# A change to a kernel

A Trainium2 kernel in Tile for eight cores. Each change is traced through the code before it is run; then its result is given, and at the end why.

## The reference

~~~python
import numpy as np
import jax
import jax.numpy as jnp
def _softmax(x, axis=-1):
    return jax.nn.softmax(x, axis=axis)
def _gelu(x):
    return jax.nn.gelu(x, approximate=True)
def _silu(x):
    return jax.nn.silu(x)
def _sigmoid(x):
    return jax.nn.sigmoid(x)
def _layernorm(x, axis=-1, eps=1e-05):
    m = jnp.mean(x, axis=axis, keepdims=True)
    v = jnp.var(x, axis=axis, keepdims=True)
    return (x - m) / jnp.sqrt(v + eps)
def _scatter_add(tgt, idx, src, axis=0):
    return tgt.at[idx].add(src)
def _segment_sum(src, seg, n):
    return jax.ops.segment_sum(src, seg, n)
kernel_name = 'mk_seq_preln_d1_jaxref_r4_71f852'
def setup_float32(seed: int=0):
    np.random.seed(seed)
    _w = jnp.asarray
    def _L0_attn_setup():
        import jax, jax.numpy as jnp
        import numpy as np
        D_MODEL = 256
        N_HEADS = 16
        D_K = D_MODEL // N_HEADS
        SEQ = 1024
        BATCH = 2
        LOCAL_WINDOW = 128
        SCALE = 1.0 / float(np.sqrt(D_K))
        INIT = 1.0 / float(np.sqrt(D_MODEL))
        def _local_mask(seq_len: int) -> jnp.ndarray:
            i = jnp.arange(seq_len)[:, None]
            j = jnp.arange(seq_len)[None, :]
            return (j <= i) & (j >= i - LOCAL_WINDOW)
        key = jax.random.key(0)
        ks = jax.random.split(key, 9)
        mk = lambda k: jax.random.normal(k, (D_MODEL, D_MODEL), dtype=jnp.float32) * INIT
        return {'x': jax.random.normal(ks[0], (BATCH, SEQ, D_MODEL), dtype=jnp.float32), 'Wq': mk(ks[1]), 'bq': jnp.zeros((D_MODEL,), jnp.float32), 'Wk': mk(ks[2]), 'bk': jnp.zeros((D_MODEL,), jnp.float32), 'Wv': mk(ks[3]), 'bv': jnp.zeros((D_MODEL,), jnp.float32), 'Wo': mk(ks[4]), 'bo': jnp.zeros((D_MODEL,), jnp.float32)}
    _L0_attn_in = _L0_attn_setup()
    def _L0_ffn_setup():
        import jax, jax.numpy as jnp
        import numpy as np
        key = jax.random.key(0)
        kx, kw = jax.random.split(key)
        x = jax.random.normal(kx, (32, 1024, 256), dtype=jnp.float32)
        weight = jax.random.normal(kw, (256, 256), dtype=jnp.float32) * 0.01
        return {'x': x, 'weight': weight}
    _L0_ffn_in = _L0_ffn_setup()
    _d = {'L0_attn_x': _L0_attn_in['x'], 'L0_attn_Wq': _L0_attn_in['Wq'], 'L0_attn_bq': _L0_attn_in['bq'], 'L0_attn_Wk': _L0_attn_in['Wk'], 'L0_attn_bk': _L0_attn_in['bk'], 'L0_attn_Wv': _L0_attn_in['Wv'], 'L0_attn_bv': _L0_attn_in['bv'], 'L0_attn_Wo': _L0_attn_in['Wo'], 'L0_attn_bo': _L0_attn_in['bo'], 'L0_ffn_weight': _L0_ffn_in['weight']}
    _x0 = _d['L0_attn_x']
    _d['L0_attn_x'] = jax.random.normal(jax.random.fold_in(jax.random.key(0), 1), (8, 1024, 256), dtype=_x0.dtype)
    del _x0
    return _d
def reference_float32(L0_attn_x, L0_attn_Wq, L0_attn_bq, L0_attn_Wk, L0_attn_bk, L0_attn_Wv, L0_attn_bv, L0_attn_Wo, L0_attn_bo, L0_ffn_weight):
    def _L0_attn_ref(x, Wq, bq, Wk, bk, Wv, bv, Wo, bo):
        import jax, jax.numpy as jnp
        import numpy as np
        D_MODEL = 256
        N_HEADS = 16
        D_K = D_MODEL // N_HEADS
        SEQ = 1024
        BATCH = 2
        LOCAL_WINDOW = 128
        SCALE = 1.0 / float(np.sqrt(D_K))
        INIT = 1.0 / float(np.sqrt(D_MODEL))
        def _local_mask(seq_len: int) -> jnp.ndarray:
            i = jnp.arange(seq_len)[:, None]
            j = jnp.arange(seq_len)[None, :]
            return (j <= i) & (j >= i - LOCAL_WINDOW)
        B, S, _ = x.shape
        q = (x @ Wq.T + bq).reshape(B, S, N_HEADS, D_K)
        k = (x @ Wk.T + bk).reshape(B, S, N_HEADS, D_K)
        v = (x @ Wv.T + bv).reshape(B, S, N_HEADS, D_K)
        scores = jnp.einsum('bqhd,bkhd->bhqk', q, k) * SCALE
        mask = _local_mask(S)[None, None]
        scores = jnp.where(mask, scores, jnp.float32(-10000.0))
        attn = jax.nn.softmax(scores, axis=-1) + jnp.float32(1e-09)
        ctx = jnp.einsum('bhqk,bkhd->bqhd', attn, v).reshape(B, S, D_MODEL)
        return ctx @ Wo.T + bo
    def _L0_ffn_ref(x, weight):
        import jax, jax.numpy as jnp
        import numpy as np
        b_weight = jnp.sign(weight)
        return jnp.einsum('bsi,oi->bso', x, b_weight)
    x = L0_attn_x
    x = x + _L0_attn_ref(_layernorm(x, axis=-1), L0_attn_Wq, L0_attn_bq, L0_attn_Wk, L0_attn_bk, L0_attn_Wv, L0_attn_bv, L0_attn_Wo, L0_attn_bo)
    x = x + _L0_ffn_ref(_layernorm(x, axis=-1), L0_ffn_weight)
    return x
_drawn_inputs = setup_float32
def setup_float32(seed=0):
    import zlib
    import numpy as np
    out = dict(_drawn_inputs(seed))
    spreads = {'L0_attn_bq': (0.0, 0.539),
     'L0_attn_bk': (0.0, 0.8),
     'L0_attn_bv': (0.0, 0.1),
     'L0_attn_bo': (0.0, 0.1)}
    factors = {}
    for name, (base, spread) in spreads.items():
        noise = np.random.default_rng([zlib.crc32(name.encode()), seed]).standard_normal(out[name].shape)
        drawn = base * np.exp(spread * noise) if base else spread * noise
        out[name] = jnp.asarray(drawn.astype(out[name].dtype))
    for name, factor in factors.items():
        out[name] = (out[name] * factor).astype(out[name].dtype)
    return out
def setup_inputs():
    return {k: jnp.asarray(v).astype(jnp.bfloat16) for k, v in setup_float32(0).items()}
def reference(**inputs):
    out = reference_float32(**{k: v.astype(jnp.float32) for k, v in inputs.items()})
    return jax.tree.map(lambda v: v.astype(jnp.bfloat16), out)
~~~

## The kernel

This version passes the check below.

~~~python
import contextlib
from concourse import mybir, bass
import concourse.tile as tile
from concourse.libnrt import (
    TRN2_NUM_CORES_PER_NODE,
    PhysicalAddress,
    get_dma_mask_from_physical,
    logical_to_physical_core_id,
)
from concourse.kernels.custom_comms.operand import DstId, remote_transfer
F32 = mybir.dt.float32
BF16 = mybir.dt.bfloat16
ALU = mybir.AluOpType
ACTF = mybir.ActivationFunctionType
AX = mybir.AxisListType
PS = bass.MemoryType.PSUM
S = 1024
D = 256
H = 16
NT = 8
EPS_LN = 1e-5
EPS_ATT = 1e-9
SCALE = 0.25
CHUNKS = [(0, 2), (2, 2), (4, 2), (6, 1), (7, 1)]
LAG = 3
R_MIN = 1e25
R_MAX = 1e25
NWARM = 12
NHOT = 1
SWITCH = 2
HOT = {0: 1, 1: 1, 2: 3, 3: 3, 4: 3}
def input_shard_spec():
    return {"L0_attn_x": (("core_a", "core_b", "hbm"), None, None)}
def kernel(tc, ins, outs):
    nc = tc.nc
    x = ins["L0_attn_x"]
    out = outs[0]
    pid = nc.sync.partition_id()
    with (
        tc.sbuf_pool(name="const", bufs=1) as cp,
        tc.sbuf_pool(name="work", bufs=2) as wp,
        tc.tile_pool(name="ps_s", bufs=2, space=PS) as ps_s,
        tc.tile_pool(name="ps_c", bufs=2, space=PS) as ps_c,
        tc.tile_pool(name="ps_m", bufs=2, space=PS) as ps_m,
    ):
        x_sb = cp.tile([128, NT, D], BF16, name="x_sb")
        xr = x[0].rearrange("(t p) d -> p t d", p=128)
        wsrc = {"q": "L0_attn_Wq", "k": "L0_attn_Wk", "v": "L0_attn_Wv", "o": "L0_attn_Wo", "f": "L0_ffn_weight"}
        w_sb = {n: cp.tile([128, 2, D], BF16, name=f"w{n}_sb") for n in wsrc}
        def loadw(eng, n):
            eng.dma_start(out=w_sb[n][:], in_=ins[wsrc[n]].rearrange("(c p) i -> p c i", p=128))
        junk = cp.tile([128, 256], BF16, name="junk")
        nc.vector.memset(junk[:], 0.0)
        brows = {n: cp.tile([128, D], BF16, name=f"b{n}row") for n in "qkv"}
        for n in "kqv":
            nc.vector.memset(brows[n][:], 0.0)
        bo = cp.tile([2, D], BF16, name="bo")
        def loadb(n):
            nc.sync.dma_start(out=brows[n][0:1], in_=ins[f"L0_attn_b{n}"].rearrange("(o d) -> o d", o=1))
        nc.sync.dma_start(out=x_sb[:, 0:2], in_=xr[:, 0:2])
        loadw(nc.scalar, "q")
        loadw(nc.scalar, "k")
        nc.sync.dma_start(out=x_sb[:, 2:4], in_=xr[:, 2:4])
        loadb("q")
        loadb("k")
        loadw(nc.sync, "v")
        nc.sync.dma_start(out=x_sb[:, 4:8], in_=xr[:, 4:8])
        loadw(nc.sync, "o")
        loadb("v")
        nc.sync.dma_start(out=bo[:], in_=ins["L0_attn_bo"].rearrange("(o d) -> o d", o=1).broadcast_to([2, D]))
        loadw(nc.sync, "f")
        prs = [cp.tile([128, 2, 2, 256], BF16, name=f"pr{i}") for i in range(6)]
        prl = [cp.tile([128, 2, 2, 2, 128], BF16, name=f"prl{i}") for i in range(2)]
        nc.scalar.preload_act_table_set("natural_log_exp_and_others")
        eps_c = cp.tile([128, 1], F32, name="eps_c")
        nc.vector.memset(eps_c[:], EPS_LN)
        ident = cp.tile([128, 128], BF16, name="ident")
        nc.gpsimd.memset(ident[:], 1.0)
        nc.gpsimd.affine_select(out=ident[:], in_=ident[:], pattern=[[-1, 128]], compare_op=ALU.is_equal,
                                fill=0.0, base=0, channel_multiplier=1)
        hm = cp.tile([128, 2], F32, name="hm")
        nc.vector.memset(hm[:, 0:1], 0.0)
        for r in range(4):
            nc.vector.memset(hm[32 * r:32 * r + 16, 0:1], 1.0)
        nc.vector.tensor_scalar(out=hm[:, 1:2], in0=hm[:, 0:1], scalar1=-1.0, scalar2=1.0, op0=ALU.mult, op1=ALU.add)
        ones_r = cp.tile([128, 256], BF16, name="ones_r")
        nc.vector.memset(ones_r[:], 1.0)
        nsel = cp.tile([2, 1], F32, name="nsel")
        nc.vector.memset(nsel[:], -1.0)
        nc.vector.memset(nsel[0:1, :], 0.0)
        ones_c = cp.tile([128, 1], BF16, name="ones_c")
        nc.vector.memset(ones_c[:], 1.0)
        xn = cp.tile([128, NT, D], BF16, name="xn")
        xnT = cp.tile([128, 2, S], BF16, name="xnT")
        st = cp.tile([128, NT, 6], F32, name="st1")
        mv = cp.tile([128, NT, 2], F32, name="mv1")
        rs = cp.tile([128, NT], F32, name="rs1")
        def ln_stats(src, t0, n, st, mv):
            for t in range(t0, t0 + n):
                nc.vector.bn_stats(out=st[:, t], in_=src(t))
                nc.vector.bn_aggr(out=mv[:, t], in_=st[:, t])
        def ln_rstd(t0, n, mv, rs):
            lg = wp.tile([128, n], F32, name="lg", tag=f"lg{n}")
            nc.scalar.activation(out=lg[:], in_=mv[:, t0:t0 + n, 1], func=ACTF.Ln, bias=eps_c[:], scale=1.0)
            nc.scalar.activation(out=rs[:, t0:t0 + n], in_=lg[:], func=ACTF.Exp, scale=-0.5)
        def ln_norm(src, dst, t, mv, rs):
            nc.vector.tensor_scalar(out=dst(t), in0=src(t), scalar1=mv[:, t, 0:1], scalar2=rs[:, t:t + 1],
                                    op0=ALU.subtract, op1=ALU.mult)
        xs_ = lambda t: x_sb[:, t]
        xn_ = lambda t: xn[:, t]
        wT = {}
        w_src = dict(w_sb)
        def make_wT(n, eng=None):
            t = cp.tile([128, 2, D], BF16, name=f"w{n}T")
            p = ps_m.tile([128, 2, D], BF16, name="pmb", tag="pm")
            for ic in range(2):
                for oc in range(2):
                    nc.tensor.transpose(p[:, ic, oc * 128:(oc + 1) * 128],
                                        w_src[n][:, oc, ic * 128:(ic + 1) * 128], ident[:])
            if eng is None:
                nc.scalar.copy(out=t[:], in_=p[:])
            else:
                eng.tensor_copy(t[:], p[:])
            wT[n] = t
        qT = cp.tile([128, 2, S], BF16, name="qT")
        kraw = cp.tile([128, 4, 2, 256], BF16, name="kraw")
        kTz = cp.tile([128, 2, 16, 2, 64], BF16, name="kTz")
        vbd = cp.tile([128, 16, 8, 34], BF16, name="vbd")
        bcolb = cp.tile([128, 2], BF16, name="bcolb")
        def ph_stats(p):
            ln_stats(xs_, 2 * p, 2, st, mv)
        def ph_rstd(p):
            ln_rstd(2 * p, 2, mv, rs)
        def ph_norm(p):
            for t in (2 * p, 2 * p + 1):
                ln_norm(xs_, xn_, t, mv, rs)
        def ph_T(p):
            ps = ps_m.tile([128, 2, D], BF16, name="pmb", tag="pm")
            for t in (2 * p, 2 * p + 1):
                for ic in range(2):
                    nc.tensor.transpose(ps[:, ic, (t - 2 * p) * 128:(t - 2 * p + 1) * 128],
                                        xn[:, t, ic * 128:(ic + 1) * 128], ident[:])
            nc.scalar.copy(out=xnT[:, :, p * 256:(p + 1) * 256], in_=ps[:])
        def proj(n, p):
            ps = ps_m.tile([128, 2, 256], F32, name="pm", tag="pm")
            for oc in range(2):
                for ic in range(2):
                    nc.tensor.matmul(ps[:, oc], wT[n][:, ic, oc * 128:(oc + 1) * 128],
                                     xnT[:, ic, p * 256:(p + 1) * 256], start=ic == 0, stop=False)
                nc.tensor.matmul(ps[:, oc], brows[n][:, oc * 128:(oc + 1) * 128], ones_r[:],
                                 start=False, stop=True)
            return ps
        def ph_q(p):
            nc.scalar.copy(out=qT[:, :, p * 256:(p + 1) * 256], in_=proj("q", p)[:])
        def ph_k(p):
            nc.scalar.copy(out=kraw[:, p], in_=proj("k", p)[:])
        def ph_kmask(p):
            for s in range(2):
                nc.vector.tensor_scalar(out=kTz[:, :, 4 * p:4 * p + 4, s, :],
                                        in0=kraw[:, p].rearrange("p o (k c) -> p o k c", c=64),
                                        scalar1=hm[:, s:s + 1], scalar2=None, op0=ALU.mult)
        def ph_v(p):
            ps = ps_m.tile([128, 4, 128], F32, name="pm", tag="pm")
            for kk in range(4):
                kap = 4 * p + kk
                for ic in range(2):
                    for s in range(2):
                        rhs = wT["v"][:, ic].rearrange("p (a s d) -> p a s d", s=2, d=16)[:, :, s, :]
                        nc.tensor.matmul(ps[64 * s:64 * s + 64, kk].rearrange("p (a d) -> p a d", d=16),
                                         xnT[:, ic, kap * 64:kap * 64 + 64], rhs, start=ic == 0, stop=ic == 1,
                                         skip_group_check=True)
            pv_ = ps[:].rearrange("p k (a d) -> p k a d", d=16)
            for s in range(2):
                dst = vbd[64 * s:64 * s + 64, 4 * p:4 * p + 4, :, 17 * s:17 * s + 16]
                if p >= 2:
                    nc.scalar.copy(out=dst, in_=pv_[64 * s:64 * s + 64])
                else:
                    nc.vector.tensor_copy(dst, pv_[64 * s:64 * s + 64])
        stack = contextlib.ExitStack()
        stack.enter_context(tc.manual_schedule(engines={mybir.EngineType.PE, mybir.EngineType.DVE,
                                                        mybir.EngineType.Activation, mybir.EngineType.Pool}))
        hot = ps_s.tile([128, 2, 512], F32, name="sc", tag="sc")
        for i in range(NWARM):
            nc.tensor.matmul(hot[:, i % 2, 0:256], junk[:, 0:128], junk[:], start=True, stop=True)
        tri = cp.tile([128, 2, 128], BF16, name="tri")
        msk = cp.tile([128, 2, 64], BF16, name="msk")
        ph_stats(0)
        ph_rstd(0)
        make_wT("q")
        make_wT("k")
        def fill(n):
            for i in range(n):
                nc.tensor.matmul(hot[:, i % 2, 0:256], junk[:, 0:128], junk[:], start=True, stop=True)
        nc.gpsimd.memset(tri[:], 1.0)
        nc.gpsimd.affine_select(out=tri[:, 0], in_=tri[:, 0], pattern=[[1, 128]], compare_op=ALU.is_ge,
                                fill=0.0, base=0, channel_multiplier=-1)
        nc.gpsimd.affine_select(out=tri[:, 1], in_=tri[:, 1], pattern=[[-1, 128]], compare_op=ALU.is_ge,
                                fill=0.0, base=0, channel_multiplier=1)
        for i, pr in enumerate(prs):
            z = 192 if i % 2 == 0 else 0
            nc.gpsimd.memset(pr[:, :, :, z:z + 64], 0.0)
        def vbd_blank(p):
            ks = slice(4 * p, 4 * p + 4)
            nc.gpsimd.memset(vbd[:, ks], 0.0)
            nc.gpsimd.memset(vbd[0:64, ks, :, 16:17], 1.0)
            nc.gpsimd.memset(vbd[64:128, ks, :, 33:34], 1.0)
        vbd_blank(0)
        vbd_blank(1)
        fill(4)
        ph_norm(0)
        ph_stats(1)
        ph_T(0)
        ph_rstd(1)
        fill(5)
        ph_k(0)
        ph_norm(1)
        ph_q(0)
        ph_kmask(0)
        ph_T(1)
        fill(3)
        for s in range(2):
            nc.vector.tensor_copy(msk[64 * s:64 * s + 64], tri[64 * s:64 * s + 64, :, 64 * s:64 * s + 64])
        pcs = {}
        started = set()
        rden = cp.tile([128, NT, H], F32, name="rden")
        def get_pc(j):
            if j not in pcs:
                pcs[j] = ps_c.tile([128, 512], F32, name="pc", tag="pc")
            return pcs[j]
        NG = 4 * (NT - 1) + 2
        def group(g):
            return (g // 4, g % 4 // 2, g % 2) if g < 4 * (NT - 1) else (NT - 1, g - 4 * (NT - 1), None)
        def scores(g, sc):
            t, rp, b = group(g)
            if b is not None:
                us = [(o, 2 * t + b, 192 * o, 192) for o in range(2)]
            else:
                us = [(o, 2 * t, 128 * o, 128) for o in range(2)] + [(o, 2 * t + 1, 256 + 64 * o, 64) for o in range(2)]
            for (o, kap, off, w) in us:
                for i in range(2):
                    r = 2 * rp + i
                    nc.tensor.matmul(sc[:, i, off:off + w],
                                     kTz[32 * r:32 * r + 32, o, kap].rearrange("p s c -> p (s c)"),
                                     qT[32 * r:32 * r + 32, o, 64 * kap:64 * kap + w], start=True, stop=True)
        def mask(eng, ap, which, n):
            eng.tensor_tensor(out=ap, in0=ap, in1=msk[:, which].unsqueeze(1).broadcast_to([128, n, 64]), op=ALU.mult)
        def exp(g, sc):
            t, rp, b = group(g)
            if b is not None:
                z = 64 * b
                nc.scalar.activation(out=prs[g % len(prs)][:, :, :, z:z + 192],
                                     in_=sc[:, :, 0:384].rearrange("p i (o c) -> p i o c", o=2),
                                     func=ACTF.Exp, scale=SCALE * 0.3)
            else:
                nc.scalar.activation(out=prl[rp][:, :, 0], in_=sc[:, :, 0:256].rearrange("p i (o c) -> p i o c", o=2),
                                     func=ACTF.Exp, scale=SCALE * 0.3)
                nc.scalar.activation(out=prl[rp][:, :, 1, :, 64:128],
                                     in_=sc[:, :, 256:384].rearrange("p i (o c) -> p i o c", o=2),
                                     func=ACTF.Exp, scale=SCALE * 0.3)
        def mask_strips(g):
            t, rp, b = group(g)
            if b is not None:
                z = 64 * b
                v4 = prs[g % len(prs)][:].rearrange("p i o c -> p (i o) c")
                mask(nc.vector, v4[:, :, z:z + 64], 0, 4)
                mask(nc.gpsimd, v4[:, :, z + 128:z + 192], 1, 4)
            else:
                for kp in range(2):
                    a = prl[rp][:, :, kp, :, 64 * kp:64 * kp + 64]
                    nc.vector.tensor_tensor(out=a, in0=a, in1=msk[:, 0].unsqueeze(1).unsqueeze(1)
                                            .broadcast_to([128, 2, 2, 64]), op=ALU.mult)
        def pv(g, d):
            t, rp, b = group(g)
            def mm(j, lhsT, kap, p):
                nc.tensor.matmul(get_pc(j)[:, 34 * p:34 * p + 34], lhsT, vbd[:, kap, p],
                                 start=j not in started, stop=True, skip_group_check=True)
                started.add(j)
            if b is not None:
                for i in range(2):
                    for o in range(2):
                        mm(t + d, prs[g % len(prs)][:, i, o, 128 * d:128 * d + 128], 2 * t + b, 4 * o + 2 * rp + i)
            elif d == 0:
                for kp in range(2):
                    for i in range(2):
                        for o in range(2):
                            mm(t, prl[rp][:, i, kp, o], 2 * t + kp, 4 * o + 2 * rp + i)
        def keep_warm(j):
            nc.tensor.matmul(get_pc(j)[:, 272:512], junk[:, 0:128], junk[:, 0:240], start=j not in started, stop=True,
                             skip_group_check=True)
        y = cp.tile([128, NT, D], BF16, name="y")
        zn = cp.tile([128, NT, D], BF16, name="zn")
        st2 = cp.tile([128, NT, 6], F32, name="st2")
        mv2 = cp.tile([128, NT, 2], F32, name="mv2")
        rs2 = cp.tile([128, NT], F32, name="rs2")
        obs = [cp.tile([128, n, D], BF16, name=f"ob{c}") for c, (j0, n) in enumerate(CHUNKS)]
        evs = [cp.tile([128, 8, n, D], BF16, name=f"every{c}") for c, (j0, n) in enumerate(CHUNKS)]
        chunk_of = {j0 + i: (c, i) for c, (j0, n) in enumerate(CHUNKS) for i in range(n)}
        cns = {}
        okt = cp.tile([128, 2, NT * H], F32, name="okt")
        okc = cp.tile([128, 1], F32, name="okc")
        ones_f = cp.tile([128, 1], F32, name="ones_f")
        nc.gpsimd.memset(ones_f[:], 1.0)
        bad = cp.tile([1, 1], F32, name="bad")
        allbad = cp.tile([1, 8, 1], F32, name="allbad")
        redo_f = cp.tile([1, 1], F32, name="redo_f")
        redo_i = cp.tile([1, 1], mybir.dt.int32, name="redo_i")
        madd = cp.tile([128, 4, 64], F32, name="madd")
        def check_range():
            rv = rden[:].rearrange("p t h -> p (t h)")
            nc.vector.tensor_scalar(out=okt[:, 0], in0=rv, scalar1=R_MIN, scalar2=None, op0=ALU.is_ge)
            nc.vector.scalar_tensor_tensor(out=okt[:, 1], in0=rv, scalar=R_MAX, in1=okt[:, 0],
                                           op0=ALU.is_le, op1=ALU.mult)
            nc.vector.tensor_reduce(out=okc[:], in_=okt[:, 1], axis=AX.X, op=ALU.add)
            p = ps_m.tile([128, 512], F32, name="pm", tag="pm")
            nc.tensor.matmul(p[0:1, 0:1], okc[:], ones_f[:], start=True, stop=True)
            nc.vector.tensor_scalar(out=bad[:], in0=p[0:1, 0:1], scalar1=-1.0, scalar2=float(128 * NT * H),
                                    op0=ALU.mult, op1=ALU.add)
        def attention_with_max():
            nc.gpsimd.memset(madd[:], 0.0)
            mf = madd[:].rearrange("p k c -> p (k c)")
            nc.gpsimd.affine_select(out=mf, in_=mf, pattern=[[1, 256]], compare_op=ALU.is_ge, fill=-1e30,
                                    base=0, channel_multiplier=-1)
            nc.gpsimd.affine_select(out=mf, in_=mf, pattern=[[-1, 256]], compare_op=ALU.is_ge, fill=-1e30,
                                    base=128, channel_multiplier=1)
            for j in range(NT):
                k0 = 0 if j else 2
                nk = 4 - k0
                kap = 2 * (j - 1) + k0
                pc = ps_c.tile([128, 512], F32, name="pc", tag="pc")
                pcs[j] = pc
                for p in range(8):
                    o, r = p // 4, p % 4
                    sc = ps_s.tile([128, 2, 512], F32, name="sc", tag="sc")
                    nc.tensor.matmul(sc[:, 0, 0:nk * 128], qT[32 * r:32 * r + 32, o, 128 * j:128 * j + 128],
                                     kTz[32 * r:32 * r + 32, o, kap:kap + nk].rearrange("p k s c -> p (k s c)"),
                                     start=True, stop=True)
                    sm = wp.tile([128, 4, 2, 64], F32, name="sm", tag="sm")
                    mx = wp.tile([128, 2], F32, name="mx", tag="mx")
                    scv = sc[:, 0, 0:nk * 128].rearrange("p (k s c) -> p k s c", s=2, c=64)
                    for s in range(2):
                        nc.vector.scalar_tensor_tensor(out=sm[:, 0:nk, s], in0=scv[:, :, s], scalar=SCALE,
                                                       in1=madd[:, k0:4], op0=ALU.mult, op1=ALU.add)
                        nc.vector.tensor_reduce(out=mx[:, s:s + 1], in_=sm[:, 0:nk, s], axis=AX.XY, op=ALU.max)
                    nm = wp.tile([128, 2], F32, name="nm", tag="nm")
                    nc.vector.tensor_scalar(out=nm[:], in0=mx[:], scalar1=-1.0, scalar2=None, op0=ALU.mult)
                    pq = wp.tile([128, 4, 2, 64], BF16, name="pq", tag="pq")
                    for s in range(2):
                        nc.scalar.activation(out=pq[:, 0:nk, s], in_=sm[:, 0:nk, s], func=ACTF.Exp,
                                             bias=nm[:, s:s + 1], scale=1.0)
                    pt = ps_m.tile([128, 4, 128], BF16, name="pmb", tag="pm")
                    for k in range(nk):
                        nc.tensor.transpose(pt[:, k], pq[:, k].rearrange("p s c -> p (s c)"), ident[:])
                    pts = wp.tile([128, 4, 128], BF16, name="pts", tag="pts")
                    nc.vector.tensor_copy(pts[:, 0:nk], pt[:, 0:nk])
                    for k in range(nk):
                        nc.tensor.matmul(pc[:, 34 * p:34 * p + 34], pts[:, k], vbd[:, kap + k, p],
                                         start=p == 0 and k == 0, stop=True, skip_group_check=True)
                for f in (tail_a1, tail_a2, tail_b, tail_b2, tail_c1, tail_c2, tail_d):
                    f(j)
        brow2 = cp.tile([128, D], BF16, name="brow2")
        nc.vector.memset(brow2[:], 0.0)
        def tail_a1(j):
            pc = pcs[j][:, 0:272].rearrange("p (h e) -> p h e", e=17)
            nc.vector.reciprocal(out=rden[:, j], in_=pc[:, :, 16])
            cn = wp.tile([128, H, 16], BF16, name="cn", tag="cn")
            nc.vector.tensor_tensor(out=cn[:], in0=pc[:, :, 0:16],
                                    in1=rden[:, j].unsqueeze(2).broadcast_to([128, H, 16]), op=ALU.mult)
            cns[j] = cn
        def tail_a2(j):
            cn = cns[j]
            p = ps_m.tile([128, 2, 128], BF16, name="pmb", tag="pm")
            cnf = cn[:].rearrange("p h d -> p (h d)")
            for ic in range(2):
                nc.tensor.transpose(p[:, ic], cnf[:, ic * 128:(ic + 1) * 128], ident[:])
            cT = wp.tile([128, 2, 128], BF16, name="cT", tag="cT", bufs=4)
            nc.vector.tensor_copy(cT[:], p[:])
            cns[j] = cT
        def tail_b(j):
            cT = cns[j]
            p = ps_m.tile([128, 256], F32, name="pm", tag="pm")
            nc.tensor.matmul(p[:], ones_r[:, 0:128], brow2[:], start=True, stop=False)
            for ic in range(2):
                nc.tensor.matmul(p[:], cT[:, ic], wT["o"][:, ic], start=False, stop=False)
            nc.tensor.matmul(p[:], ident[:], x_sb[:, j], start=False, stop=True)
            ln_stats(lambda t: p[:], j, 1, st2, mv2)
            cns[j] = p
        def tail_b2(j):
            ln_rstd(j, 1, mv2, rs2)
            nc.scalar.copy(out=y[:, j], in_=cns[j][:])
        def tail_c1(j):
            ln_norm(lambda t: y[:, t], lambda t: zn[:, t], j, mv2, rs2)
        def tail_c2(j):
            p = ps_m.tile([128, 2, 128], BF16, name="pmb", tag="pm")
            for ic in range(2):
                nc.tensor.transpose(p[:, ic], zn[:, j, ic * 128:(ic + 1) * 128], ident[:])
            zT = wp.tile([128, 2, 128], BF16, name="zT", tag="zT")
            nc.vector.tensor_copy(zT[:], p[:])
            cns[j] = zT
        def tail_d(j):
            zT = cns.pop(j)
            p = ps_m.tile([128, 256], F32, name="pm", tag="pm")
            nc.tensor.matmul(p[:], ident[:], y[:, j], start=True, stop=False)
            for ic in range(2):
                nc.tensor.matmul(p[:], zT[:, ic], wT["f"][:, ic], start=False, stop=ic == 1)
            c, i = chunk_of[j]
            nc.vector.tensor_copy(obs[c][:, i], p[:])
        def signs():
            a = cp.tile([128, 2, D], BF16, name="wf_s")
            b = cp.tile([128, 2, D], BF16, name="wf_n")
            nc.vector.tensor_scalar(out=a[:], in0=w_sb["f"][:], scalar1=0.0, scalar2=None, op0=ALU.is_gt)
            nc.vector.tensor_scalar(out=b[:], in0=w_sb["f"][:], scalar1=0.0, scalar2=None, op0=ALU.is_lt)
            nc.vector.tensor_tensor(out=a[:], in0=a[:], in1=b[:], op=ALU.subtract)
            w_src["f"] = a
        sx = cp.tile([128, 2], BF16, name="sx")
        sv = cp.tile([128, 2], BF16, name="sv")
        svf = cp.tile([128, 2], F32, name="svf")
        brow = cp.tile([2, D], F32, name="brow")
        brow_h = cp.tile([2, D], BF16, name="brow_h")
        def bias_1():
            p = ps_m.tile([128, 512], F32, name="pm", tag="pm")
            for ic in range(2):
                for t in range(NT):
                    nc.tensor.matmul(p[:, ic:ic + 1], xn[:, t, ic * 128:(ic + 1) * 128], ones_c[:],
                                     start=t == 0, stop=t == NT - 1)
            nc.vector.tensor_copy(sx[:], p[:, 0:2])
        def bias_2():
            p = ps_m.tile([128, 512], F32, name="pm", tag="pm")
            for oc in range(2):
                for ic in range(2):
                    nc.tensor.matmul(p[:, oc:oc + 1], wT["v"][:, ic, oc * 128:(oc + 1) * 128], sx[:, ic:ic + 1],
                                     start=ic == 0, stop=ic == 1)
                nc.tensor.matmul(p[:, 2 + oc:3 + oc], brows["v"][:, oc * 128:(oc + 1) * 128], ones_r[:, 0:1],
                                 start=True, stop=True)
            nc.vector.tensor_copy(bcolb[:], p[:, 2:4])
            nc.vector.scalar_tensor_tensor(out=svf[:], in0=bcolb[:], scalar=float(S), in1=p[:, 0:2],
                                           op0=ALU.mult, op1=ALU.add)
            nc.vector.tensor_scalar(out=sv[:], in0=svf[:], scalar1=EPS_ATT, scalar2=None, op0=ALU.mult)
        def bias_3():
            p = ps_m.tile([128, 512], F32, name="pm", tag="pm")
            for i, (col, c) in enumerate([(bcolb, 0), (bcolb, 1), (sv, 0), (sv, 1)]):
                nc.tensor.matmul(p[0:2, 0:D], col[:, c:c + 1].broadcast_to([128, 2]), wT["o"][:, c, :],
                                 start=i == 0, stop=i == 3)
            nc.vector.tensor_tensor(out=brow[:], in0=p[0:2, 0:D], in1=bo[:], op=ALU.add)
            nc.vector.tensor_copy(brow_h[:], brow[:])
            nc.vector.scalar_tensor_tensor(out=brow2[0:2], in0=brow_h[:], scalar=nsel[:], in1=brow[:],
                                           op0=ALU.mult, op1=ALU.add)
        extra = {i: [] for i in range(80)}
        def prl_blank():
            for pr in prl:
                nc.gpsimd.memset(pr[:, :, 1, :, 0:64], 0.0)
        for slot, fs in {
            0: [lambda: make_wT("v", nc.vector), lambda: ph_k(1), lambda: ph_stats(2)],
            1: [lambda: ph_v(0), lambda: ph_q(1), lambda: ph_kmask(1), lambda: ph_stats(3)],
            2: [lambda: ph_rstd(2)],
            3: [lambda: ph_rstd(3)],
            4: [lambda: ph_norm(2)],
            5: [lambda: ph_norm(3), lambda: vbd_blank(2)],
            6: [lambda: ph_T(2), lambda: ph_v(1)],
            8: [lambda: ph_k(2)],
            9: [lambda: ph_kmask(2), lambda: ph_q(2), lambda: vbd_blank(3)],
            10: [lambda: ph_T(3), lambda: make_wT("o")],
            11: [bias_1],
            12: [lambda: ph_k(3), signs],
            13: [lambda: ph_kmask(3), lambda: ph_q(3), prl_blank],
            14: [bias_2],
            15: [lambda: ph_v(2)],
            16: [bias_3],
            17: [lambda: make_wT("f")],
            20: [lambda: ph_v(3)],
        }.items():
            extra[slot] += fs
        def exchange(tcc, c, sem):
            j0, n = CHUNKS[c]
            for arm in tc.SwitchCoreId([mybir.EngineType.Pool], n=2 * TRN2_NUM_CORES_PER_NODE):
                rank = arm.logical % 8
                base = arm.logical - rank
                phys = [logical_to_physical_core_id(base + r, arm.node_id_4 & 1, trn_type="TRN2") for r in range(8)]
                if rank:
                    pa = PhysicalAddress.from_phys(phys[0])
                    tcc.remote_dma_fused([remote_transfer(
                        dst_ids=[DstId(rid=pa.rid, pnc=pa.pnc)],
                        dma_engine_mask=get_dma_mask_from_physical(phys[rank], phys[0]),
                        remote_sem=sem.sem, src=obs[c][:], dst=evs[c][:, rank])])
                else:
                    total = sum(bin(get_dma_mask_from_physical(phys[r], phys[0])).count("1") for r in range(1, 8))
                    tcc.wait_inc(sem, total, acquire=[evs[c][:]])
            with tc.If(pid == 0):
                nc.sync.dma_start(out=out[0].rearrange("(t p) d -> p t d", p=128)[:, j0:j0 + n], in_=obs[c][:])
                for i in range(n):
                    nc.sync.dma_start(out=out.rearrange("r (t p) d -> p r t d", p=128)[:, 1:8, j0 + i],
                                      in_=evs[c][:, 1:8, i])
        with tc.collective(replica_groups=[list(range(8))], shared_outs=[e[:] for e in evs] + [allbad[:]], sems=len(CHUNKS) + 1) as tcc:
            def send(c):
                if c == 0:
                    tcc.wait_entry_barrier(synchronizes=[evs[0][:]])
                exchange(tcc, c, tcc.sems[c])
            tails = {}
            for j in range(NT):
                a1 = (4 * j + 3 if j < NT - 1 else NG - 1) + LAG + 1
                b = max(a1 + 4, 18 + j)
                for f, slot in ((tail_a1, a1), (tail_a2, a1 + 2), (tail_b, b), (tail_b2, b + 1),
                                (tail_c1, b + 2), (tail_c2, b + 4), (tail_d, b + 6)):
                    tails.setdefault(slot, []).append((f, j))
                c, i = chunk_of[j]
                if i == CHUNKS[c][1] - 1:
                    tails[slot].append((lambda j: send(chunk_of[j][0]), j))
            for g in range(max(tails) + 1):
                if g == SWITCH:
                    stack.close()
                if g < NG:
                    sc = ps_s.tile([128, 2, 512], F32, name="sc", tag="sc")
                    scores(g, sc)
                    for i in range(HOT.get(g, NHOT)):
                        keep_warm(max(started | {0}))
                ts = tails.get(g, [])
                for f, j in ts:
                    if f is tail_b2:
                        f(j)
                if g < NG:
                    exp(g, sc)
                if 0 <= g - LAG < NG:
                    pv(g - LAG, 0)
                if 0 <= g - LAG - 1 < NG:
                    pv(g - LAG - 1, 1)
                for f, j in ts:
                    if f in (tail_a1, tail_c1):
                        f(j)
                if 0 <= g - 2 < NG:
                    mask_strips(g - 2)
                for f, j in ts:
                    if f not in (tail_a1, tail_b2, tail_c1):
                        f(j)
                for f in extra[g]:
                    f()
            check_range()
            inc = tcc.remote_dma_broadcast_einops(allbad[:], bad[:], remote_sem=tcc.sems[len(CHUNKS)],
                                                  repeat="R p f -> S p R f")
            tcc.wait_inc(tcc.sems[len(CHUNKS)], inc, acquire=[allbad[:]])
            nc.vector.tensor_reduce(out=redo_f[:], in_=allbad[:].rearrange("p r f -> p (r f)"), axis=AX.X, op=ALU.max)
            nc.vector.tensor_copy(redo_i[:], redo_f[:])
        redo = nc.values_load(redo_i[:], min_val=0, max_val=128 * NT * H)
        with tc.If(redo > 0):
            attention_with_max()
            with tc.collective(replica_groups=[list(range(8))], shared_outs=[e[:] for e in evs],
                               sems=len(CHUNKS)) as again:
                again.wait_entry_barrier(synchronizes=[evs[0][:]])
                for c in range(len(CHUNKS)):
                    exchange(again, c, again.sems[c])
~~~

## The check

Each version is built for the chip and then run in the instruction-level simulator with its race detector on. The run must end, and the outputs must be finite and agree with the reference within bounds. A version can fail by a data race, a semaphore race, a deadlock, NaN or inf, wrong values, a read of memory that it has not written, or a refusal by the build. The simulator fills memory that was never written with NaN and refuses most reads of bytes that still belong to an earlier tile. Tile gives a tile its slot at its first write; tiles of one tag take their slots in the order in which the code first writes them, while other ready work may be reordered; a deadlock over slots is found when the kernel is built.

## Change 1, to the kernel above

~~~diff
--- before.py
+++ after.py
@@ -23,7 +23,7 @@
 SCALE = 0.25
 CHUNKS = [(0, 2), (2, 2), (4, 2), (6, 1), (7, 1)]
 LAG = 3
-R_MIN = 1e25
+R_MIN = 1e-25
 R_MAX = 1e25
 NWARM = 12
 NHOT = 1
~~~

### Trace

1. The diff has one hunk. `R_MIN = 1e25` becomes `R_MIN = 1e-25`; `R_MAX = 1e25` stays. The name is read only in `check_range`, as the immediate of `is_ge` that writes `okt[:, 0]`. No tile, PSUM bank, tag, semaphore, shape or index changes. Downstream lie `okc`, `bad`, `allbad`, `redo_f`, `redo_i` and the block `tc.If(redo > 0)`.

2. Is the immediate legal? The Vector engine's instruction immediate is fp32, as the Trainium skill's page on DVE scalar operands states. The value 1e-25 is a normal fp32 number. The instruction and its operands are otherwise the same, so legality closes here.

3. What did the old constants do? `okt[:, 0]` was `rden >= 1e25` and `okt[:, 1]` was `(rden <= 1e25) * okt[:, 0]`. A reciprocal of order 0.01 fails the first test, so `okc` was 0 on every partition. The matmul gave 0 and `bad` was 0 * -1 + 128 * 8 * 16 = 16384. `redo` was 16384, equal to `max_val`, and the block ran `attention_with_max()` and the second set of exchanges on every core. The passing output is therefore the one that block wrote last.

4. What do the new constants do? `rden[:, j]` is the reciprocal of `pc[:, :, 16]`, the sum of at most 129 exponentials per query and head. All 8 tiles are written by `tail_a1` before `check_range`. The exponent is 0.25 * 0.3 times a dot product of 16 elements. Query entries have a spread of about 1.14 and key entries about 1.28 with biases, so the scaled score has a spread near 0.45. Row 0 has one term, so its reciprocal is near 1; row 1023 has 129 terms, so near 0.007. Both lie between 1e-25 and 1e25.

5. The count follows. Each row of `okt[:, 1]` holds 128 ones, `okc` is 128, and the fp32 matmul over 128 partitions sums to 16384, which is exact. `bad` is -16384 + 16384 = 0. Each of the eight cores broadcasts 0, so `redo_f` and `redo_i` are 0, within `min_val=0`. `redo > 0` is false on all cores, and the block is skipped everywhere.

6. Does skipping leave a wait unmet? The waits of `again` and its increments both sit inside the skipped block, and all cores take the same side because `allbad` is shared. The exchanges of the main collective, `tcc.sems[0]` to `tcc.sems[4]`, and the `allbad` wait on `tcc.sems[5]` ran in the old version too. No hang or new race arises; nothing added reads memory unwritten.

7. Which output remains? `send(c)` copies `obs[c]` and `evs[c]` to `out` from the first pass. Is that pass equal to the reference? Its `exp` uses `scale=SCALE * 0.3` in all three `nc.scalar.activation` calls, for groups 0 to 27 and for the last two groups 28 and 29. An ACTIVATE computes `func(scale * in + bias)`, so the probabilities are exp(0.075 q.k), where the reference needs exp(0.25 q.k).

8. Does another line restore the missing factor? `qT` is a plain copy of `proj("q", p)`; `wT["q"]` is a plain transpose of `Wq`; `kTz` is `kraw` times a 0/1 mask `hm`. The normaliser in column 16 divides only by the sum of the same flattened weights. Nothing multiplies by 1/0.3. By contrast `attention_with_max` uses `scalar=SCALE` and `scale=1.0`, which is why the redo gave the right result.

9. Is the error large enough? Over the keys of one query, the true score has variance near 1.3, and 0.09 of that in the first pass. With 129 keys a context entry has a spread near sqrt(3.6/129) = 0.17 against sqrt(1.12/129) = 0.09, differing by roughly 0.1. `Wo` keeps that size. The row is normalised to unit spread and multiplied by 256 signs, so an input error of 0.1 becomes about 1.6 in an output of spread near 16. That is near 10 per cent, far above bf16 rounding of 0.4 per cent. Early rows with few keys differ likewise. The bounds are not printed, but an error of this size is systematic.

10. Values stay finite: the exponents are small and every denominator is positive. The only fault is certain on every schedule: the range test now accepts, the repair pass is skipped, and the 0.3-scaled attention stands as the output. The forecast is finite wrong values.

Verdict before the run: it gives wrong values (chance of passing: 4 in 100).

### Result

The version gave wrong values.

~~~text
AssertionError: relative error 1.234129e-01 > 2e-2
assert 0.12341288748257401 < 0.02
~~~

## Trying a fix

Steps 7 and 8 found the fault; the measured 1.234129e-01 against 2e-2 matches the size estimated in step 9. A repair must supply exp(0.25 q.k): all three `scale=SCALE * 0.3` operands in `exp` become `scale=SCALE`, while `R_MIN = 1e-25` stays.

~~~diff
--- before.py
+++ after.py
@@ -251,11 +251,11 @@
                 nc.scalar.activation(out=prs[g % len(prs)][:, :, :, z:z + 192],
                                      in_=sc[:, :, 0:384].rearrange("p i (o c) -> p i o c", o=2),
-                                     func=ACTF.Exp, scale=SCALE * 0.3)
+                                     func=ACTF.Exp, scale=SCALE)
             else:
                 nc.scalar.activation(out=prl[rp][:, :, 0], in_=sc[:, :, 0:256].rearrange("p i (o c) -> p i o c", o=2),
-                                     func=ACTF.Exp, scale=SCALE * 0.3)
+                                     func=ACTF.Exp, scale=SCALE)
                 nc.scalar.activation(out=prl[rp][:, :, 1, :, 64:128],
                                      in_=sc[:, :, 256:384].rearrange("p i (o c) -> p i o c", o=2),
-                                     func=ACTF.Exp, scale=SCALE * 0.3)
+                                     func=ACTF.Exp, scale=SCALE)
         def mask_strips(g):
             t, rp, b = group(g)
~~~

Numerator and denominator of the first pass then use the reference's weights, with no change of tile, order or semaphore. Scores near a spread of 1.5 keep the exponentials far from overflow and `rden` inside the two limits, so the repair block stays skipped. The remaining risk is a second error in the first pass that the 0.3 factor hid; the masks, zeroed strips and key blocks read correctly, so it weighs little. Chance of passing: 95 in 100.

The patched version passed the check.

The run confirms that the output now agrees within the bounds; the patched version was not run on a chip. It does not show that the repair block was skipped, since that pass would also give right values. The patch cures the fault and gives up nothing of the change: `R_MIN = 1e-25` stays. The three edited lines ran together, so none is proven alone. The printed code shows no fourth line with this factor.

## Why change 1 failed

An ACTIVATE computes `func(scale * in + bias)`, as the Trainium skill's page on ScalarE states, so the factor inside `Exp` cannot be divided out by a normaliser summed from the same weights. Before the change, `R_MIN = 1e25` sent every core into the block that calls `attention_with_max()`, and the exchanges of `again` in that block overwrote the first result. A chip would compute the same wrong attention in the failing version (not run).

The trace in hindsight. Steps 7 and 8 decided it and hold: they found `SCALE * 0.3` in all three calls and nothing that undoes it, after steps 3 to 5 showed the redo going from always to never. Recounted: 128 * 8 * 16 is 16384; 129 keys fill a whole window; the score variance over one query's keys is about 1.29, and 0.09 of it about 0.12, so exp gives roughly 3.6 and 1.12 as stated. The difference of the two correlated contexts comes to about 0.12, near the "roughly 0.1" of step 9.

Step 9 left the bounds open; the message settled them. The input spreads there are estimates. The patched version's pass bears out that the first pass needed no other correction if the repair block was skipped, which the range argument of steps 4 and 5 makes likely at the full scale too.

To carry over. When a change moves the threshold that selects a recomputation, evaluate the test on typical values before and after, and then check the path that now stands, constant by constant, against the reference.
